# A change to a kernel

A Trainium2 kernel in raw Bass. Each change is traced through the code before it is run; then its result is given, and at the end why.

## The kernel

This version passes the check below. Parts that the changes do not touch are left out, as marked.

~~~python
from contextlib import ExitStack, contextmanager
import numpy as np
import concourse.bass as bass
from concourse import mybir
F32 = mybir.dt.float32
F32R = mybir.dt.float32r
I32 = mybir.dt.int32
U8 = mybir.dt.uint8
ALU = mybir.AluOpType
ACT = mybir.ActivationFunctionType
P = 128
F = 256
C = F // P
J = 4
B = J * P
# ... lines 16 to 23 left out
        self.N, self.E = nodes, edges
        self.NB = -(-nodes // B)
# ... lines 26 to 28 left out
        self.ET = -(-edges // P)
        self.EB = -(-self.ET // J)
# ... lines 31 to 37 left out
def mm3(pe, out, lhs, rhs, first, last):
    pe.matmul(out, lhs[0], rhs[0], start=first, stop=False)
    pe.matmul(out, lhs[0], rhs[1], start=False, stop=False)
    return pe.matmul(out, lhs[1], rhs[0], start=False, stop=last)
# ... lines 42 to 52 left out
def quarters(i):
    return tuple((4 * i + q, q) for q in range(4))
def batch_steps(engine, n, step, ahead):
    loops = (n - ahead) // 4
    for k in range(-4, 4):
        step(k, k % 4)
    with engine.Fori(1, loops) as i:
        for k, q in quarters(i):
            step(k, q)
    for k in range(4 * loops, n + 1):
        step(k, k % 4)
def batch_of(n):
    return lambda k: not isinstance(k, int) or 0 <= k < n
# ... lines 66 to 69 left out
def edges0(nc, A, K, S):
    with ExitStack() as c:
        used = c.enter_context(stage_semaphores(nc))
        def sb(name, shape, dt=F32):
            return c.enter_context(nc.sbuf_tensor(name, shape, dt))
        def sem(name):
            used.append(nc.alloc_semaphore(name))
            return used[-1]
# ... lines 78 to 83 left out
        raw_w0 = msg[:].rearrange("p a c e -> p (a c e)")[:, 0:3 * C * F].rearrange("p (n c o) -> p n c o", n=3, c=C)
        spare = S.EB % 4
        raw_m = attr[:, spare].rearrange("p c e -> p (c e)")[:, 0:(NBLK - M1) * P].rearrange("p (n o) -> p n o", o=P)
        wm_h, wm_l = sb("wm_h", [P, NBLK - M1, P], F32R), sb("wm_l", [P, NBLK - M1, P], F32R)
        rows, rows_h, rows_l = sb("rows", [4, F]), sb("rows_h", [4, F], F32R), sb("rows_l", [4, F])
        keep_h, keep_l = sb("keep_h", [4, 1]), sb("keep_l", [4, 1])
        dst_i, nxt_i = sb("dst_i", [P, S.TC], I32), sb("nxt_i", [P, S.TC], I32)
        prev_i = sb("prev_i", [P, S.TC], I32)
# ... lines 92 to 110 stand in the diff
        bases_full = [sem(f"e0_bases_full{q}") for q in range(3)]
        cont_full = sem("e0_cont_full")
# ... lines 113 to 119 stand in the diff
        block = c.enter_context(nc.Block())
        EB = S.EB
        @block.sync
        def _(sp):
# ... lines 124 to 132 left out
            sp.dma_start(run_i[:], A["dst_r"]).then_inc(run_full, 16)
# ... lines 134 to 137 left out
            load_attr(1)
            load_bases(0)
            sp.wait_ge(run_done, 1)
            sp.dma_start(A["cont"].rearrange("(t p) -> t p", p=P), run[:]).then_inc(run_kept, 16)
# ... lines 142 to 147 stand in the diff
            load_bases(1)
            load_attr(3)
            load_bases(2)
            sp.dma_start(rows[:], A["rel_rows"]).then_inc(wm_full, 16)
            sp.dma_start(K.b3[:], A["M_b3"].rearrange("(a f) -> a f", a=1).to_broadcast([P, F])).then_inc(wm_full, 16)
            for k in range(4, EB):
# ... lines 154 to 159 stand in the diff
        def _(pool):
            bound = pool.to_reg(S.N - 1)
            def gather(k):
                if k >= 3:
                    pool.wait_ge(turned, k - 2)
                for j in range(J):
                    t = k * J + j
                    pool.indirect_dma_start(
# ... lines 168 to 182 stand in the diff
                               pattern=[[-1, P]], channel_multiplier=1).then_inc(consts, 1)
            pool.wait_ge(src_full, 16)
# ... lines 185 to 200 stand in the diff
                pe.wait_ge(edge_full[k % 3], 64 * (k // 3 + 1))
                if k >= 2:
                    pe.wait_ge(added, k - 1)
                for cc in range(C):
# ... lines 205 to 218 left out
            def back(k):
                pe.wait_ge(scanned, k + 1)
                if k >= 1:
                    pe.wait_ge(kept, k)
# ... lines 223 to 226 left out
            pe.wait_ge(consts, 1)
# ... lines 228 to 230 left out
            for k in range(EB + 1):
                if k + 2 < EB:
                    turn(k + 2)
                if k < EB:
# ... lines 235 to 237 left out
            pe.wait_ge(gelu_done, EB)
            pe.wait_ge(mlp_done, 1)
            for ic in range(C):
                last = mm3(pe, pU[:, 0, 0:P], (wm_h[:, ic], wm_l[:, ic]), (hid_h[:, ic], hid_l[:, ic]), ic == 0, ic == C - 1)
            last.then_inc(product, 1)
            pe.wait_ge(mlp_done, 2)
# ... lines 244 to 250 stand in the diff
                at = slice(n * S.piece, (n + 1) * S.piece if n < EB - 1 else S.N)
                act.dma_start(A["y"][at, :], A["x"][at, :]).then_inc(K.copied, 16)
            def hi(k):
                act.wait_ge(added, k + 1)
                if k >= 1:
                    act.wait_ge(u_done, k)
                act.activation(e_h[:], attr[:, k % 4], ACT.Copy).then_inc(hi_done, 1)
# ... lines 258 to 266 left out
            def keep(k):
                act.wait_ge(backed, k + 1)
                act.activation(K.sums[:, k * J:(k + 1) * J], pS[:], ACT.Copy).then_inc(kept, 1)
# ... lines 270 to 273 left out
            for k in range(EB + 1):
                if k + 2 < EB:
                    copy(k + 2)
                if k + 1 < EB:
                    hi(k + 1)
                if k < EB:
# ... lines 280 to 283 left out
            for n, func in ((0, ACT.Sigmoid), (1, ACT.Tanh), (2, ACT.Sigmoid)):
                act.activation(gate[:, n], K.gate_b[:, n * C:(n + 1) * C], func).then_inc(gates_on, 1)
            act.wait_ge(cell_done, 1)
            act.activation(cell_t[:], cell[:], ACT.Tanh).then_inc(gates_on, 1)
# ... lines 288 to 294 stand in the diff
            link = sem("dve_link")
            def then(ins):
                nonlocal t
                t += 1
                ins.then_inc(link, 1)
                dve.wait_ge(link, t)
            def add(k):
                dve.wait_ge(turned, k + 1)
                dve.wait_ge(attr_full[k % 4], 16 * (k // 4 + 1))
                dve.tensor_tensor(out=attr[:, k % 4], in0=pT[k % 2][:], in1=attr[:, k % 4], op=ALU.add).then_inc(added, 1)
            def lo(k):
                dve.wait_ge(hi_done, k + 1)
                dve.tensor_tensor(out=e_l[:], in0=attr[:, k % 4], in1=e_h[:].bitcast(F32),
                                  op=ALU.subtract).then_inc(lo_done, 1)
# ... lines 309 to 312 left out
            def sums(k):
# ... lines 314 to 318 left out
                for cc in range(C):
                    start = msg[:, (k - 1) % 3, cc, B - 1:B] if k else 0.0
                    last = dve.tensor_tensor_scan(msg[:, k % 3, cc], cont[:, k * B:(k + 1) * B], msg[:, k % 3, cc], start,
                                                  ALU.mult, ALU.add)
                last.then_inc(scanned, 1)
            dve.wait_ge(run_full, 32)
            dve.tensor_tensor(out=run[:], in0=run_i[:], in1=before_i[:], op=ALU.is_equal).then_inc(run_done, 1)
            dve.wait_ge(w0_full, 16)
            dve.tensor_copy(K.w0_h[:], raw_w0).then_inc(w0_split, 1)
            dve.wait_ge(w0_split, 1)
            dve.tensor_tensor(out=K.w0_l[:], in0=raw_w0, in1=K.w0_h[:].bitcast(F32), op=ALU.subtract).then_inc(w0_split, 1)
            dve.wait_ge(w0_split, 2)
# ... lines 331 to 338 stand in the diff
            dve.tensor_scalar(out=K.dst_gather[:], in0=dst_i[:], scalar1=0, scalar2=None, op0=ALU.max)
            then(dve.tensor_copy(K.dst_f[:], dst_i[:]))
# ... lines 341 to 347 stand in the diff
                if k + 1 < EB:
                    lo(k + 1)
                message(k)
                sums(k)
            dve.wait_ge(cols_full, 16)
            dve.tensor_tensor(out=K.gate_b[:], in0=K.cols[:, 0:GATES * C], in1=K.cols[:, GATES * C:2 * GATES * C],
                              op=ALU.add).then_inc(biases, 1)
            dve.wait_ge(wm_full, 48)
            then(dve.tensor_copy(wm_h[:], raw_m))
            then(dve.tensor_tensor(out=wm_l[:], in0=raw_m, in1=wm_h[:].bitcast(F32), op=ALU.subtract))
            then(dve.tensor_copy(rows_h[:], rows[:]))
            then(dve.tensor_tensor(out=rows_l[:], in0=rows[:], in1=rows_h[:].bitcast(F32), op=ALU.subtract))
            then(dve.tensor_scalar(out=keep_l[:], in0=K.part[0:4], scalar1=2.0, scalar2=None, op0=ALU.is_ge))
            then(dve.tensor_scalar(out=keep_h[:], in0=K.part[0:4], scalar1=2.0, scalar2=None, op0=ALU.is_lt))
            then(dve.tensor_scalar(out=K.row_rel[:], in0=keep_l[:], scalar1=-2.0, scalar2=K.part[0:4, 0:1],
                                   op0=ALU.mult, op1=ALU.add))
            then(dve.tensor_scalar(out=rows_l[:], in0=rows_l[:], scalar1=keep_l[:, 0:1], scalar2=None, op0=ALU.mult))
            then(dve.scalar_tensor_tensor(out=K.rows[:], in0=rows_h[:].bitcast(F32), scalar=keep_h[:, 0:1],
                                          in1=rows_l[:], op0=ALU.mult, op1=ALU.add))
            dve.wait_ge(gates_on, 3)
            dve.tensor_tensor(out=cell[:], in0=gate[:, 0], in1=gate[:, 1], op=ALU.mult).then_inc(cell_done, 1)
            dve.wait_ge(gates_on, 4)
            dve.tensor_tensor(out=hid[:], in0=gate[:, 2], in1=cell_t[:], op=ALU.mult).then_inc(hid_done, 1)
            dve.wait_ge(hid_done, 1)
# ... lines 372 to 381 stand in the diff
    full = t[0:(S.NB - 1) * B, :].rearrange("(n p j) f -> n p (j f)", p=P, j=J)
    def at(k):
        if isinstance(k, int) and k == S.NB - 1:
            return t[S.last_node:S.N, :].rearrange("(p j) f -> p (j f)", j=J)
        return full[bass.ds(k, 1)].rearrange("o p f -> (o p) f")
# ... lines 387 to 391 left out
def bn_coefficients(sem, sb, K, which, stats, coef, name):
    mv, var, rstd, tmp = (sb(f"{name}_mv", [P, C, 2]), sb(f"{name}_var", [P, C]), sb(f"{name}_rstd", [P, C]),
                          sb(f"{name}_tmp", [P, 2, C]))
    step, var_ready, rstd_ready, ready = (sem(f"{name}_step"), sem(f"{name}_var_ready"), sem(f"{name}_rstd_ready"),
                                          sem(f"{name}_ready"))
    b, g, be = (K.bn[:, 3 * which + n] for n in range(3))
    def on_vector(dve):
        for cc in range(C):
            last = dve.bn_aggr(mv[:, cc], stats[:, cc].rearrange("p n s -> p (n s)"))
        last.then_inc(step, 1)
        dve.wait_ge(step, 1)
        dve.tensor_scalar(out=var[:], in0=mv[:, :, 1], scalar1=EPS, scalar2=None, op0=ALU.add).then_inc(var_ready, 1)
        dve.tensor_tensor(out=tmp[:, 0], in0=mv[:, :, 0], in1=b, op=ALU.add).then_inc(step, 1)
        dve.wait_ge(step, 2)
        dve.tensor_tensor(out=tmp[:, 1], in0=b, in1=tmp[:, 0], op=ALU.subtract)
        dve.wait_ge(rstd_ready, 1)
        dve.tensor_tensor(out=coef[:, 0], in0=g, in1=rstd[:], op=ALU.mult).then_inc(step, 1)
        dve.wait_ge(step, 3)
        dve.tensor_tensor(out=tmp[:, 0], in0=tmp[:, 1], in1=coef[:, 0], op=ALU.mult).then_inc(step, 1)
        dve.wait_ge(step, 4)
        dve.tensor_tensor(out=coef[:, 1], in0=tmp[:, 0], in1=be, op=ALU.add).then_inc(ready, 1)
# ... lines 413 to 416 left out
def dense1(nc, A, K, S):
    with ExitStack() as c:
        used = c.enter_context(stage_semaphores(nc))
        def sb(name, shape, dt=F32):
            return c.enter_context(nc.sbuf_tensor(name, shape, dt))
        def sem(name):
            used.append(nc.alloc_semaphore(name))
            return used[-1]
        y = sb("d1_y", [P, 4, J * F])
        y_h, y_l = sb("d1_y_h", [P, 2, C, B], F32R), sb("d1_y_l", [P, 2, C, B], F32R)
# ... lines 427 to 456 stand in the diff
            def turn(k, q):
                b = q % 2
                pe.wait_ge(full[q], 4 * (k - q) + 16)
                wait(pe, lo_done, k - 1)
                for cc in range(C):
                    for j in range(J):
                        at = j * F + cc * P
                        last = pe.transpose(pT[b][:, cc, j * P:(j + 1) * P], y[:, q, at:at + P], K.ident[:])
                last.then_inc(turned, 1)
            def multiply(k, q):
# ... lines 467 to 474 left out
                last.then_inc(product, 1)
# ... lines 476 to 485 left out
        def _(act):
            act.sem_inc(h_done, 2)
            def hi(k, b):
                act.wait_ge(turned, k + 1)
                wait(act, product, k)
                act.activation(y_h[:, b], pT[b][:], ACT.Copy).then_inc(hi_done, 1)
            def out(k, q):
                act.wait_ge(stats_done, k + 1)
                wait(act, stored[q], 4 * (k - q))
                act.activation(h[:, q].rearrange("p (c n) -> p c n", c=C), pH[q % 2][:], ACT.Copy).then_inc(h_done, 1)
            def halve(n):
                piece = K.sums[:, bass.ds(n * J, J)]
# ... lines 498 to 513 stand in the diff
            out(S.NB - 2, 0)
            out(S.NB - 1, 1)
        @block.vector
        def _(dve):
            def lo(k, b):
                dve.wait_ge(hi_done, k + 1)
                dve.tensor_tensor(out=y_l[:, b], in0=pT[b][:], in1=y_h[:, b].bitcast(F32), op=ALU.subtract).then_inc(lo_done, 1)
            def stats(k, b, tail=False):
                dve.wait_ge(product, k + 2)
                dve.sem_inc(past, 1)
# ... lines 524 to 540 left out
def dense2(nc, A, K, S):
    with ExitStack() as c:
        used = c.enter_context(stage_semaphores(nc))
        def sb(name, shape, dt=F32):
            return c.enter_context(nc.sbuf_tensor(name, shape, dt))
        def sem(name):
            used.append(nc.alloc_semaphore(name))
            return used[-1]
        h1 = sb("d2_h1", [P, 4, C * B])
# ... lines 550 to 553 left out
        full, stored = [sem(f"d2_full{n}") for n in range(4)], [sem(f"d2_stored{n}") for n in range(4)]
        added = [sem(f"d2_added{n}") for n in range(4)]
        relu_done, hi_done, lo_done, product, stats_done, h_done, dve_past = (
# ... lines 557 to 560 left out
        _, coef2_vector, coef2_pool = bn_coefficients(sem, sb, K, 1, K.stats2, K.coef2, "bn2")
        block = c.enter_context(nc.Block())
        loops = (S.NB - 2) // 4
        real = batch_of(S.NB)
        @block.sync
        def _(sp):
            def load_h1(k, q):
                sp.dma_start(h1[:, q], A["h1"][bass.ds(k, 1)].rearrange("o p f -> (o p) f")).then_inc(full[q], 16)
            for q in range(4):
                load_h1(q, q)
            def step(k, q):
                h1_next, h_now = (k + 6, k - 1) if isinstance(k, int) else (sp.snap(k + 6), sp.snap(k - 1))
                if real(k + 6) and real(k + 2):
                    sp.wait_ge(relu_done, k + 3)
                    load_h1(h1_next, (q + 2) % 4)
                if real(k - 1):
                    b = (q - 1) % 4
                    sp.wait_ge(h_done, k + 2)
                    sp.dma_start(A["h2"][bass.ds(h_now, 1)].rearrange("o p f -> (o p) f"), h[:, b]).then_inc(stored[b], 16)
            batch_steps(sp, S.NB, step, 7)
            for q in range(4):
                sp.wait_ge(stored[q], 16 * ((S.NB - 1 - q) // 4 + 1))
        @block.tensor
        def _(pe):
            pe.sem_inc(product, 1)
            def multiply(k, b):
                pe.wait_ge(lo_done, k + 1)
                pe.wait_ge(h_done, k + 1)
                for oc in range(C):
                    for ic in range(C):
                        cols = slice(oc * P, (oc + 1) * P)
                        last = mm3(pe, pH[b][:, oc], (K.w0_h[:, 2, ic, cols], K.w0_l[:, 2, ic, cols]),
                                   (r_h[:, b, ic], r_l[:, b, ic]), ic == 0, ic == C - 1)
                last.then_inc(product, 1)
            with pe.Fori(0, S.NB // 2) as i:
                for k, b in halves(i):
                    multiply(k, b)
        @block.scalar
        def _(act):
            act.sem_inc(h_done, 2)
            act.wait_ge(coef_ready, 1)
            def relu(k, q):
                act.wait_ge(full[q], 4 * (k - q) + 16)
                wait(act, lo_done, k - 1)
                for cc in range(C):
                    last = act.activation(r[:, q % 2, cc], h1[:, q, cc * B:(cc + 1) * B], ACT.Relu,
                                          bias=coef[:, 1, cc:cc + 1], scale=coef[:, 0, cc:cc + 1])
                last.then_inc(relu_done, 1)
            def out(k, q):
                act.wait_ge(stats_done, k + 1)
                wait(act, stored[q], 4 * (k - q))
                act.activation(h[:, q].rearrange("p (c n) -> p c n", c=C), pH[q % 2][:], ACT.Copy).then_inc(h_done, 1)
# ... lines 613 to 626 left out
        def _(pool):
            coef_pool(pool)
            bound = pool.to_reg(S.N - 1)
            for k in range(S.NB):
                if k >= 4:
                    pool.wait_ge(added[k % 4], 16 * (k // 4))
                pool.indirect_dma_start(
                    out=A["y"], out_offset=bass.IndirectOffsetOnAxis(ap=K.target[:, k:k + 1], axis=0),
                    in_=K.sums[:, k], in_offset=None, compute_op=ALU.add,
                    bounds_check=bound, oob_is_err=False).then_inc(added[k % 4], 16)
            coef2_pool(pool)
            for q in range(4):
                pool.wait_ge(added[q], 16 * ((S.NB - 1 - q) // 4 + 1))
        @block.vector
        def _(dve):
            coef_vector(dve)
            def parts(k, b):
                dve.wait_ge(relu_done, k + 1)
                wait(dve, product, k)
                dve.sem_inc(dve_past, 1)
                dve.tensor_copy(r_h[:, b], r[:, b]).then_inc(hi_done, 1)
                dve.wait_ge(hi_done, k + 1)
                dve.tensor_tensor(out=r_l[:, b], in0=r[:, b], in1=r_h[:, b].bitcast(F32), op=ALU.subtract).then_inc(lo_done, 1)
            def stats(k, b, tail=False):
                dve.wait_ge(product, k + 2)
                dve.sem_inc(dve_past, 1)
# ... lines 653 to 670 left out
            dve.sem_inc(dve_past, 1)
# ... lines 672 to 676 left out
def row_moments(dve, mv, stats, past, done):
    dve.sem_inc(past, 1)
# ... lines 679 to 681 left out
def dense3(nc, A, K, S):
    with ExitStack() as c:
        used = c.enter_context(stage_semaphores(nc))
        def sb(name, shape, dt=F32):
            return c.enter_context(nc.sbuf_tensor(name, shape, dt))
        def sem(name):
            used.append(nc.alloc_semaphore(name))
            return used[-1]
# ... lines 690 to 704 left out
        relu_done, turned, s_done, st1_done, st2_done, x1_done, x1_rest, u_done, o_done = (
# ... lines 706 to 710 left out
        block = c.enter_context(nc.Block())
        real = batch_of(S.NB)
# ... lines 713 to 716 left out
        def _(sp):
            rows = node_rows(A["y"], S)
            x1_rows, out_rows = node_rows(A["x1"], S), node_rows(A["out"], S)
            def load_h2(k, q):
                sp.dma_start(h2[:, q], A["h2"][bass.ds(k, 1)].rearrange("o p f -> (o p) f")).then_inc(h2_full[q], 16)
            def load_y(k, q):
                sp.dma_start(y[:, q], rows(k)).then_inc(y_full[q], 16)
# ... lines 724 to 730 left out
            def step(k, q):
                h2_next, y_next, x1_now, o_now = at(k + 8), at(k + 7), at(k + 1), at(k - 1)
                if real(k + 8) and real(k + 4):
                    sp.wait_ge(relu_done, k + 5)
                    load_h2(h2_next, q)
                if real(k + 7) and real(k + 3):
                    sp.wait_ge(s_done, k + 4)
                    load_y(y_next, (q + 3) % 4)
                if real(k + 1):
                    sp.wait_ge(x1_done, k + 2)
                    sp.wait_ge(x1_rest, k + 2)
                    b, some = (q + 1) % 4, fresh(k + 1)
                    sp.dma_start(x1_rows(x1_now)[some], x1[some, b].rearrange("p j f -> p (j f)")).then_inc(x1_out[b], 16)
                if real(k - 1):
                    sp.wait_ge(o_done, k)
                    b, some = (q - 1) % 4, fresh(k - 1)
                    sp.dma_start(out_rows(o_now)[some], o[some, b].rearrange("p j f -> p (j f)")).then_inc(o_out[b], 16)
# ... lines 748 to 752 left out
        def _(pe):
            def turn(k, b):
                pe.wait_ge(relu_done, k + 1)
                wait(pe, s_done, k - 1)
                for j in range(J):
                    for cc in range(C):
                        last = pe.transpose(pN[b][:, j, cc * P:(cc + 1) * P], r[:, b, cc, j * P:(j + 1) * P], K.ident[:])
                last.then_inc(turned, 1)
            turn(0, 0)
            turn(1, 1)
            with pe.Fori(0, (S.NB - 2) // 2) as i:
                for k, b in halves(i):
                    turn(k + 2, b)
        @block.scalar
        def _(act):
            def relu(k, q):
                act.wait_ge(h2_full[q], 4 * (k - q) + 16)
                wait(act, turned, k - 1)
                for cc in range(C):
                    last = act.activation(r[:, q % 2, cc], h2[:, q, cc * B:(cc + 1) * B], ACT.Relu,
                                          bias=K.coef2[:, 1, cc:cc + 1], scale=K.coef2[:, 0, cc:cc + 1])
                last.then_inc(relu_done, 1)
# ... lines 775 to 789 left out
            def step(k, q):
                if real(k + 1):
                    x1_part(k + 1, (q + 1) % 4)
                if real(k + 4):
                    relu(k + 4, q)
                if real(k - 1):
                    normed(k - 1, (q - 1) % 4)
# ... lines 797 to 799 left out
        def _(pool):
            def deviations(k, q):
                now = both(k)
                pool.wait_ge(mv_done, k + 4)
                pool.sem_inc(past, 1)
                pool.tensor_scalar(out=nm[:, q, now], in0=mv[:, q, now, 0], scalar1=-1.0, scalar2=None, op0=ALU.mult)
                pool.tensor_scalar(out=v[:, q, now], in0=mv[:, q, now, 1], scalar1=EPS, scalar2=None, op0=ALU.add).then_inc(v_done, 1)
                pool.wait_ge(v_done, k + 4)
                pool.tensor_tensor(out=rs[:, q, now], in0=v[:, q, now], in1=K.minus_half[:, now], op=ALU.pow).then_inc(rs_done, 1)
                pool.wait_ge(rs_done, k + 4)
                pool.tensor_tensor(out=nb[:, q, now], in0=nm[:, q, now], in1=rs[:, q, now], op=ALU.mult).then_inc(nb_done, 1)
            def add_base(k, q):
                pool.wait_ge(x1_done, k + 1)
                pool.wait_ge(x1_rest, k + 1)
                wait(pool, o_done, k - 3)
                wide = K.base[:].rearrange("p (o f) -> p o f", o=1).to_broadcast([P, J, F])
                pool.tensor_tensor(out=u[:, q], in0=x1[:, q], in1=wide, op=ALU.add).then_inc(u_done, 1)
            def step(k, q):
                if real(k + 1):
                    add_base(k + 1, (q + 1) % 4)
                if real(k + 3) or real(k):
                    deviations(k, q)
            batch_steps(pool, S.NB, step, 4)
        @block.vector
        def _(dve):
            def add(k, q):
# ... lines 826 to 839 left out
            def step(k, q):
                if real(k + 3):
                    add(k + 3, (q + 3) % 4)
                if real(k):
                    dve.wait_ge(u_done, k + 1)
                    row_stats(dve, st2[:, q], u[:, q], st2_done)
                if real(k + 1):
                    normed(k + 1, (q + 1) % 4)
                if real(k + 3):
                    dve.wait_ge(s_done, k + 4)
                    row_stats(dve, st1[:, q], s[:, (q + 3) % 4], st1_done)
                if real(k + 3) or real(k):
                    if real(k):
                        dve.wait_ge(st2_done, k + 1)
                    if real(k + 3):
                        dve.wait_ge(st1_done, k + 4)
                    dve.sem_inc(dve_past, 1)
                    for j in range(both(k).start, both(k).stop):
                        last = dve.bn_aggr(mv[:, q, j], st1[:, q, j] if j < J else st2[:, q, j - J])
                    last.then_inc(mv_done, 1)
# ... lines 860 to 864 left out
def edges1(nc, A, K, S):
    with ExitStack() as c:
        used = c.enter_context(stage_semaphores(nc))
        def sb(name, shape, dt=F32):
            return c.enter_context(nc.sbuf_tensor(name, shape, dt))
        def sem(name):
            used.append(nc.alloc_semaphore("e1_" + name))
            return used[-1]
# ... lines 873 to 904 left out
        rel_done, relu_done, mult_done, hid_hi, hid_lo = (sem(n) for n in
# ... lines 906 to 914 left out
        block = c.enter_context(nc.Block())
        EB = S.EB
        def real(k):
            return not isinstance(k, int) or 0 <= k < EB
        def steps(engine, step, ahead=2):
            for k in (-2, -1, 0):
                step(k, k % 2)
            loops = (EB - 1 - ahead) // 2
# ... lines 923 to 928 left out
        def _(sp):
            full = (EB - 1) * B
            def load(k, b):
                at = k if isinstance(k, int) else sp.snap(k)
                wait(sp, masked, k - 1)
                for t, src in ((dst_row, "dst"), (rel_row, "rel")):
                    sp.dma_start(t[:, b], A[src][0:full].rearrange("(b e) -> b e", e=B)[bass.ds(at, 1)]
                                 .to_broadcast([P, B])).then_inc(rows_full[b], 16)
            load(0, 0)
            load(1, 1)
            with sp.Fori(1, (EB - 1) // 2) as i:
                for k, b in halves(i):
                    load(k, b)
            sp.wait_ge(masked, EB - 2)
            for t, src in ((dst_row, "dst"), (rel_row, "rel")):
                sp.dma_start(t[:, 0, 0:S.tail_edges], A[src][full:S.E].rearrange("(a e) -> a e", a=1)
                             .to_broadcast([P, S.tail_edges])).then_inc(rows_full[0], 16)
        @block.gpsimd
        def _(pool):
            last_node = pool.to_reg(S.N - 1)
            def fetch(b, into, which, full):
                for j in range(J):
                    pool.indirect_dma_start(
                        out=into[:, b, j], out_offset=None, in_=A["x1"],
                        in_offset=bass.IndirectOffsetOnAxis(ap=idx[:, which, b, j:j + 1], axis=0),
                        bounds_check=last_node, oob_is_err=False).then_inc(full[b], 16)
# ... lines 955 to 958 left out
            def step(k, b):
# ... lines 960 to 970 left out
                if real(k + 1):
                    if not (isinstance(k, int) and k < 1):
                        pool.wait_ge(u_done, k)
                        pool.sem_inc(past, 1)
                    pool.tensor_copy(idx[:, 1, 1 - b], K.dst_gather[:, bass.ds((k + 1) * J, J)]).then_inc(idx_dst, 1)
                    pool.wait_ge(idx_dst, k + 2)
                    pool.sem_inc(past, 1)
                    fetch(1 - b, xd, 1, xd_full)
                if real(k - 1):
                    pool.wait_ge(mv_done, k)
                    pool.sem_inc(past, 1)
                    pool.tensor_scalar(out=v[:], in0=mv[:, :, 1], scalar1=EPS, scalar2=None, op0=ALU.add).then_inc(v_done, 1)
                    pool.wait_ge(v_done, k)
                    pool.tensor_tensor(out=rs[:], in0=v[:], in1=K.minus_half[:, 0:J], op=ALU.pow).then_inc(rs_done, 1)
                if real(k + 4):
                    pool.wait_ge(turned, k + 3)
                    pool.sem_inc(past, 1)
                    fetch_src(k + 4, b)
                if real(k - 1):
                    if not (isinstance(k, int) and k < 3):
                        pool.wait_ge(o_out[1 - b], (k - 1 - (1 - b)) * 32)
                        pool.sem_inc(past, 1)
                    pool.tensor_copy(idx[:, 2, 1 - b], K.target[:, bass.ds((k - 1) * J, J)]).then_inc(idx_out, 1)
                    pool.wait_ge(idx_out, k)
                    pool.sem_inc(past, 1)
                    pool.wait_ge(o_done, k)
                    pool.sem_inc(past, 1)
                    for j in range(J):
                        pool.indirect_dma_start(
                            out=A["out"], out_offset=bass.IndirectOffsetOnAxis(ap=idx[:, 2, 1 - b, j:j + 1], axis=0),
                            in_=o[:, 1 - b, j], in_offset=None, bounds_check=last_node,
                            oob_is_err=False).then_inc(o_out[1 - b], 16)
            def fetch_src(k, b):
                pool.tensor_copy(idx[:, 0, b], K.src[:, bass.ds(k * J, J)]).then_inc(idx_src, 1)
                pool.wait_ge(idx_src, k + 1)
                pool.sem_inc(past, 1)
# ... lines 1007 to 1010 left out
            for b in range(2):
                pool.wait_ge(o_out[b], 64 * ((EB - 1 - b) // 2 + 1))
        @block.tensor
        def _(pe):
# ... lines 1015 to 1021 left out
            def relation(k, r):
                pe.wait_ge(xt_lo, k + 1)
                for oc in range(C):
                    if r or not (isinstance(k, int) and k == 0):
                        pe.wait_ge(relu_done, C * (2 * k + r - 1) + oc + 1)
# ... lines 1027 to 1042 left out
            def segment_sums(k, b):
                pe.wait_ge(msg_done, k + 1)
                pe.wait_ge(xt_lo, min(k + 2, EB) if isinstance(k, int) else k + 2)
# ... lines 1046 to 1070 left out
            def mlp2(k):
                pe.wait_ge(m1_lo, k + 1)
                mm3(pe, pG[:, 1], (K.wl_h[:, M2], K.wl_l[:, M2]), (m1p[0][:], m1p[1][:]), True, True).then_inc(m2_done, 1)
            def mlp3(k):
                pe.wait_ge(m2_lo, k + 1)
                pe.wait_ge(msg_done, min(k + 2, EB) if isinstance(k, int) else k + 2)
# ... lines 1077 to 1080 left out
            def step(k, b):
                if real(k + 1):
                    relation(k + 1, 0)
                if real(k - 1):
                    mlp2(k - 1)
                if real(k + 1):
                    relation(k + 1, 1)
                if real(k):
                    gates(k, 0)
                if real(k - 1):
                    mlp3(k - 1)
                if real(k):
                    gates(k, 1)
                if real(k + 2):
                    turn(k + 2, b)
                if real(k):
                    gates(k, 2)
                if real(k + 1):
                    second_layer(k + 1, 1 - b)
                if real(k):
                    mlp1(k)
                if real(k + 1):
                    segment_sums(k + 1, 1 - b)
            steps(pe, step)
        @block.scalar
        def _(act):
            def relation(k, r):
                wait(act, m_done, k)
                for cc in range(C):
                    act.wait_ge(rel_done, C * (2 * k + r) + cc + 1)
                    act.activation(hid[r][:, cc], pR[:, cc], ACT.Relu,
                                   bias=K.rel_b[:, r * C + cc:r * C + cc + 1]).then_inc(relu_done, 1)
# ... lines 1113 to 1115 left out
            def gates(k, g, func):
                for cc in range(C):
                    act.wait_ge(gate_done, C * (GATES * k + g) + cc + 1)
                    act.activation(gate[g][:, cc], pG[:, cc], func,
                                   bias=K.gate_b[:, g * C + cc:g * C + cc + 1]).then_inc(gate_on, 1)
            def step(k, b):
# ... lines 1122 to 1127 left out
                if real(k - 1):
                    act.wait_ge(m2_done, k)
                    wait(act, y_done, k - 1)
                    act.activation(m2[:], pG[:, 1], ACT.Relu, bias=K.m_b[:, 1:2]).then_inc(m2_on, 1)
# ... lines 1132 to 1154 left out
                if real(k + 1):
                    act.wait_ge(m_done, k + 2)
                    wait(act, sum_done, k + 1)
                    act.activation(msg[:], pM[:], ACT.Relu).then_inc(msg_done, 1)
                if real(k):
                    act.wait_ge(m1_done, k + 1)
                    act.activation(m1[:], pG[:, 0], ACT.Relu, bias=K.m_b[:, 0:1]).then_inc(m1_on, 1)
# ... lines 1162 to 1165 left out
        def _(dve):
            def low(parts, whole, hi_done, lo_done, count):
                dve.wait_ge(hi_done, count)
                dve.tensor_tensor(out=parts[1][:], in0=whole, in1=parts[0][:].bitcast(F32), op=ALU.subtract).then_inc(lo_done, 1)
            def masks(k, b):
# ... lines 1171 to 1173 left out
                rows = dst_row[:, b].rearrange("p (j e) -> p j e", j=J)
# ... lines 1175 to 1193 left out
            def step(k, b):
                if real(k):
                    for cc in range(C):
                        dve.wait_ge(agg_hi, C * k + cc + 1)
                        dve.tensor_tensor(out=aggp[1][:, cc], in0=agg[:, cc], in1=aggp[0][:, cc].bitcast(F32),
                                          op=ALU.subtract).then_inc(agg_lo, 1)
                if real(k - 1):
                    low(m2p, m2[:], m2_hi, m2_lo, k)
                if real(k - 1):
# ... lines 1203 to 1205 left out
                    dve.tensor_tensor(out=u[:], in0=pM[:], in1=xd[:, 1 - b], op=ALU.add).then_inc(u_done, 1)
# ... lines 1207 to 1243 left out
            steps(dve, step)
class Persistent:
    def __init__(self, nc, c, S):
        def sb(name, shape, dt=F32):
            return c.enter_context(nc.sbuf_tensor("k_" + name, shape, dt))
        self.ident = sb("ident", [P, P])
        self.w0_h, self.w0_l = sb("w0_h", [P, 3, C, F], F32R), sb("w0_l", [P, 3, C, F], F32R)
        self.rows, self.row_rel = sb("rows", [4, F], F32R), sb("row_rel", [4, 1])
        self.src, self.dst_gather = sb("src", [P, S.TC], I32), sb("dst_gather", [P, S.TC], I32)
        self.target = sb("target", [P, S.TC], I32)
# ... lines 1254 to 1259 stand in the diff
        self.rel_b, self.m_b = self.cols[:, 12:16], self.cols[:, 16:18]
        self.bn = self.cols[:, 18:30].rearrange("p (n c) -> p n c", c=C)
        self.b_pre = self.cols[:, 30:32]
        self.b3, self.base = sb("b3", [P, F]), sb("base", [P, F])
        self.copied = c.enter_context(nc.semaphore("copied"))
        self.wl_full = c.enter_context(nc.semaphore("wl_full"))
def build(nc, A, nodes, edges):
    S = Shapes(nodes, edges)
    for name, shape in (("y", (S.N, F)), ("x1", (S.N, F)),
# ... lines 1269 to 1274 stand in the diff
        K = Persistent(nc, c, S)
        with sb("sums", [P, S.TC, F]) as K.sums:
            edges0(nc, A, K, S)
            with sb("stats", [P, C, S.NB, 6]) as K.stats, sb("stats2", [P, C, S.NB, 6]) as K.stats2:
# ... lines 1279 to 1285 left out
def laid_out(i):
    E = i["src"].shape[0]
    S = Shapes(i["x"].shape[0], E)
# ... lines 1289 to 1295 left out
    dst_r = dst.reshape(S.TC, P)
    before = np.concatenate([np.full(1, -5, np.int32), dst[:-1]]).reshape(S.TC, P)
    after = np.concatenate([dst[1:], np.full(1, -1, np.int32)]).reshape(S.TC, P)
# ... lines 1299 to 1303 left out
    wt += [W_ih[rows, chunks[ic]].T for ic in range(C) for rows in gate_chunks]
    wt += [W1[:, chunks[ic]].T for ic in range(C)] + [W2.T] + [W3[chunks[oc]].T for oc in range(C)]
    cols = [i[n][rows].reshape(P, 1) for n in ("L1_gnn_b_ih", "L1_gnn_b_hh") for rows in gate_chunks]
    cols += [columns(i["L1_gnn_b_rel"][r]) for r in range(2)]
    cols += [columns(i["L1_gnn_" + n]) for n in ("b1", "b2")]
    cols += [columns(i["L0_gnn_" + n]) for n in ("b1", "g1", "be1", "b2", "g2", "be2", "b_pre")]
# ... lines 1310 to 1315 stand in the diff
        "wt": np.stack(wt, 1), "cols": np.concatenate(cols, 1),
        "rel_rows": np.concatenate([i["L1_gnn_b_rel"]] * 2, 0),
    }
def kernel(**inputs):
# ... lines 1320 to 1322 left out
    arrays, A = {}, {}
    for name, value in laid_out({n: np.asarray(v) for n, v in inputs.items()}).items():
        a = np.ascontiguousarray(value)
        arrays[f"in_{name}"] = a
        A[name] = nc.dram_tensor(f"in_{name}", a.shape, mybir.dt.from_np(a.dtype), kind="ExternalInput").ap()
    nodes, edges = inputs["x"].shape[0], inputs["src"].shape[0]
    A["out"] = nc.dram_tensor("out_0", (nodes, F), F32, kind="ExternalOutput").ap()
    build(nc, A, nodes, edges)
    return run_bass_kernel_spmd(nc, [arrays], core_ids=[0]).results[0]["out_0"]
~~~

## The check

Each version is built for the chip and then run in the instruction-level simulator with its race detector on. The run must end, and the outputs must be finite and agree with the reference within bounds. A version can fail by a data race, a semaphore race, a deadlock, NaN or inf, wrong values, a read of memory that it has not written, or a refusal by the build. The simulator fills memory that was never written with NaN and refuses most reads of bytes that still belong to an earlier tile.

## Change 1, to the kernel above

~~~diff
--- before.py
+++ after.py
@@ -92,19 +92,21 @@
         run_i, before_i = sb("run_i", [S.TC, P], I32), sb("before_i", [S.TC, P], I32)
         run = sb("run", [S.TC, P], U8)
         slot = sb("slot", [P, S.TC], I32)
+        first_i, end_i = sb("first_i", [S.NB, S.ET], I32), sb("end_i", [S.NB, 1], I32)
+        end, starts_in = sb("end", [S.NB, 1]), sb("starts_in", [S.NB, S.ET])
+        count, need = sb("count", [S.NB, 1]), sb("need", [S.NB, 1], I32)
         slot_f, differs, pick = sb("slot_f", [P, S.TC]), sb("differs", [P, S.TC]), sb("pick", [P, S.TC])
         gate = sb("gate", [P, GATES, C])
         cell, cell_t, hid = sb("cell", [P, C]), sb("cell_t", [P, C]), sb("hid", [P, C])
         hid_h, hid_l = sb("hid_h", [P, C, P], F32R), sb("hid_l", [P, C, P], F32R)
         a1, a1h, a1l = sb("a1", [P, P]), sb("a1h", [P, P], F32R), sb("a1l", [P, P], F32R)
-        a2, a2h, a2l = sb("a2", [P, P]), sb("a2h", [P, P], F32R), sb("a2l", [P, P], F32R)
         pT = [c.enter_context(nc.psum_tensor(f"pT{n}", [P, C, B], F32)) for n in range(2)]
         pU = c.enter_context(nc.psum_tensor("pU", [P, C, B], F32))
         pS = c.enter_context(nc.psum_tensor("pS", [P, J, F], F32))
         src_full, run_full, index_full, w0_full, cols_full, wm_full = (
             sem("e0_src_full"), sem("e0_run_full"), sem("e0_index_full"), sem("e0_w0_full"), sem("e0_cols_full"), sem("e0_wm_full"))
-        consts, zeroed, tables, run_done, run_kept = (
-            sem("e0_consts"), sem("e0_zeroed"), sem("e0_tables"), sem("e0_run"), sem("e0_run_kept"))
+        consts, zeroed, run_done, run_kept = (
+            sem("e0_consts"), sem("e0_zeroed"), sem("e0_run"), sem("e0_run_kept"))
         w0_split, piece_full = sem("e0_w0_split"), sem("e0_piece_full")
         edge_full = [sem(f"e0_edge_full{q}") for q in range(3)]
         attr_full = [sem(f"e0_attr_full{q}") for q in range(4)]
@@ -113,7 +115,7 @@
         turned, added, hi_done, lo_done, u_done, gelu_done = (
             sem("e0_turned"), sem("e0_added"), sem("e0_hi"), sem("e0_lo"), sem("e0_u"), sem("e0_gelu"))
         msg_done, scanned, backed, kept = sem("e0_msg"), sem("e0_scanned"), sem("e0_backed"), sem("e0_kept")
-        landed = [sem(f"e0_landed{q}") for q in range(8)]
+        need_done, need_kept = sem("e0_need"), sem("e0_need_kept")
         biases, cell_done, hid_done, gates_on, mlp_done, relu_done, product = (
             sem("e0_biases"), sem("e0_cell"), sem("e0_hid"), sem("e0_gates_on"), sem("e0_mlp"), sem("e0_relu"),
             sem("e0_product"))
@@ -142,6 +144,7 @@
             sp.dma_start(dst_i[:], A["dst_t"]).then_inc(index_full, 16)
             sp.dma_start(nxt_i[:], A["next_t"]).then_inc(index_full, 16)
             sp.dma_start(prev_i[:], A["tile_before"]).then_inc(index_full, 16)
+            sp.dma_start(first_i[:], A["tile_first"]).then_inc(index_full, 16)
             sp.wait_ge(run_kept, 16)
             sp.dma_start(cont[:], A["cont"].rearrange("(a e) -> a e", a=1).to_broadcast([P, S.TC * P])).then_inc(cont_full, 16)
             load_attr(2)
@@ -154,6 +157,10 @@
                 load_attr(k)
                 load_bases(k - 1)
             load_bases(EB - 1)
+            sp.wait_ge(need_done, 1)
+            sp.dma_start(A["need"].rearrange("(n o) -> n o", o=1), need[:]).then_inc(need_kept, 16)
+            sp.wait_ge(need_kept, 16)
+            sp.dma_start(K.need[:], A["need"].rearrange("(o n) -> o n", o=1)).then_inc(need_kept, 16)
             sp.wait_ge(lo_done, EB - 3)
             sp.dma_start(raw_m, A["wt"][:, M1:NBLK]).then_inc(wm_full, 16)
         @block.gpsimd
@@ -168,15 +175,6 @@
                         out=edge[:, k % 3, j], out_offset=None, in_=A["x"],
                         in_offset=bass.IndirectOffsetOnAxis(ap=K.src[:, t:t + 1], axis=0),
                         bounds_check=bound, oob_is_err=False).then_inc(edge_full[k % 3], 16)
-            def scatter(t):
-                if t % J == 0:
-                    pool.wait_ge(kept, t // J + 1)
-                if t >= 8:
-                    pool.wait_ge(landed[t % 8], 16 * (t // 8))
-                pool.indirect_dma_start(
-                    out=A["y"], out_offset=bass.IndirectOffsetOnAxis(ap=K.target[:, t:t + 1], axis=0),
-                    in_=K.sums[:, t], in_offset=None, compute_op=ALU.add,
-                    bounds_check=bound, oob_is_err=False).then_inc(landed[t % 8], 16)
             pool.memset(K.ident[:], 0.0).then_inc(zeroed, 1)
             pool.wait_ge(zeroed, 1)
             pool.affine_select(out=K.ident[:], in_=K.ident[:], compare_op=ALU.not_equal, fill=1.0, base=0,
@@ -185,16 +183,11 @@
             for k in range(3):
                 gather(k)
             pool.iota(slot[:], pattern=[[P, S.TC]], base=S.N, channel_multiplier=1).then_inc(consts, 1)
+            pool.iota(end_i[:], pattern=[[0, 1]], base=B, channel_multiplier=B).then_inc(consts, 1)
             pool.iota(K.part_i[:], pattern=[[0, 1]], base=0, channel_multiplier=1).then_inc(consts, 1)
             pool.memset(K.minus_half[:], -0.5).then_inc(consts, 1)
             for k in range(3, EB):
                 gather(k)
-            pool.wait_ge(tables, 1)
-            pool.wait_ge(K.copied, 16 * EB)
-            for t in range(S.ET):
-                scatter(t)
-            for q in range(8):
-                pool.wait_ge(landed[q], 16 * ((S.ET - 1 - q) // 8 + 1))
         @block.tensor
         def _(pe):
             def turn(k):
@@ -244,7 +237,7 @@
             mm3(pe, pU[:, 0, 0:P], (wm_h[:, M2 - M1], wm_l[:, M2 - M1]), (a1h[:], a1l[:]), True, True).then_inc(product, 1)
             pe.wait_ge(mlp_done, 3)
             w3_h, w3_l = (w[:, M3 - M1:M3 - M1 + C].rearrange("p b o -> p (b o)") for w in (wm_h, wm_l))
-            mm3(pe, pU[:, 0, 0:F], (a2h[:], a2l[:]), (w3_h, w3_l), True, True).then_inc(product, 1)
+            mm3(pe, pU[:, 0, 0:F], (a1h[:], a1l[:]), (w3_h, w3_l), True, True).then_inc(product, 1)
         @block.scalar
         def _(act):
             def copy(n):
@@ -288,7 +281,7 @@
             act.wait_ge(product, 1)
             act.activation(a1[:], pU[:, 0, 0:P], ACT.Relu, bias=K.m_b[:, 0:1]).then_inc(relu_done, 1)
             act.wait_ge(product, 2)
-            act.activation(a2[:], pU[:, 0, 0:P], ACT.Relu, bias=K.m_b[:, 1:2]).then_inc(relu_done, 1)
+            act.activation(a1[:], pU[:, 0, 0:P], ACT.Relu, bias=K.m_b[:, 1:2]).then_inc(relu_done, 1)
         @block.vector
         def _(dve):
             t = 0
@@ -331,8 +324,8 @@
             add(0)
             lo(0)
             add(1)
-            dve.wait_ge(consts, 4)
-            dve.wait_ge(index_full, 48)
+            dve.wait_ge(consts, 5)
+            dve.wait_ge(index_full, 64)
             dve.tensor_copy(K.part[:], K.part_i[:])
             dve.tensor_copy(slot_f[:], slot[:])
             dve.tensor_copy(K.prev[:], prev_i[:])
@@ -341,7 +334,11 @@
             then(dve.tensor_tensor(out=differs[:], in0=dst_i[:], in1=nxt_i[:], op=ALU.not_equal))
             then(dve.tensor_tensor(out=pick[:], in0=K.dst_f[:], in1=slot_f[:], op=ALU.subtract))
             then(dve.tensor_tensor(out=pick[:], in0=pick[:], in1=differs[:], op=ALU.mult))
-            dve.tensor_tensor(out=K.target[:], in0=pick[:], in1=slot_f[:], op=ALU.add).then_inc(tables, 1)
+            dve.tensor_tensor(out=K.target[:], in0=pick[:], in1=slot_f[:], op=ALU.add)
+            then(dve.tensor_copy(end[:], end_i[:]))
+            then(dve.tensor_scalar(out=starts_in[:], in0=first_i[:], scalar1=end[:, 0:1], scalar2=None, op0=ALU.is_lt))
+            then(dve.tensor_reduce(out=count[:], in_=starts_in[:], axis=mybir.AxisListType.X, op=ALU.add))
+            dve.tensor_scalar(out=need[:], in0=count[:], scalar1=1.0, scalar2=None, op0=ALU.max).then_inc(need_done, 1)
             for k in range(EB):
                 if k + 2 < EB:
                     add(k + 2)
@@ -372,10 +369,10 @@
             wide = hid[:].rearrange("p (c o) -> p c o", o=1).to_broadcast([P, C, P])
             then(dve.tensor_copy(hid_h[:], wide))
             dve.tensor_tensor(out=hid_l[:], in0=wide, in1=hid_h[:].bitcast(F32), op=ALU.subtract).then_inc(mlp_done, 1)
-            for n, (a, h, l) in enumerate(((a1, a1h, a1l), (a2, a2h, a2l))):
+            for n in range(2):
                 dve.wait_ge(relu_done, n + 1)
-                then(dve.tensor_copy(h[:], a[:]))
-                dve.tensor_tensor(out=l[:], in0=a[:], in1=h[:].bitcast(F32), op=ALU.subtract).then_inc(mlp_done, 1)
+                then(dve.tensor_copy(a1h[:], a1[:]))
+                dve.tensor_tensor(out=a1l[:], in0=a1[:], in1=a1h[:].bitcast(F32), op=ALU.subtract).then_inc(mlp_done, 1)
             dve.wait_ge(product, 3)
             then(dve.tensor_tensor(out=K.base[:], in0=pU[:, 0, 0:F], in1=K.b3[:], op=ALU.add))
 def node_rows(t, S):
@@ -427,30 +424,44 @@
         h = sb("d1_h", [P, 4, C * B])
         pT = [c.enter_context(nc.psum_tensor(f"d1_pT{n}", [P, C, B], F32)) for n in range(2)]
         pH = [c.enter_context(nc.psum_tensor(f"d1_pH{n}", [P, C, B], F32)) for n in range(2)]
+        added, landed = [sem(f"d1_added{n}") for n in range(4)], sem("d1_landed")
         full, stored = [sem(f"d1_full{n}") for n in range(4)], [sem(f"d1_stored{n}") for n in range(4)]
         turned, hi_done, lo_done, product, stats_done, h_done, past = (
             sem("d1_turned"), sem("d1_hi"), sem("d1_lo"), sem("d1_product"), sem("d1_stats"), sem("d1_h_done"),
             sem("d1_past"))
         block = c.enter_context(nc.Block())
         loops = (S.NB - 2) // 4
-        real = batch_of(S.NB)
         @block.sync
         def _(sp):
             rows = node_rows(A["y"], S)
-            for q in range(4):
-                sp.dma_start(y[:, q], rows(q)).then_inc(full[q], 16)
-            def step(k, q):
-                y_next, h_now = (k + 5, k - 1) if isinstance(k, int) else (sp.snap(k + 5), sp.snap(k - 1))
-                if real(k + 5) and real(k + 1):
+            def load_y(k):
+                needed = sp.value_load(K.need[0:1, k:k + 1], min_val=1, max_val=S.ET)
+                sp.wait_ge(landed, needed)
+                sp.dma_start(y[:, k % 4], rows(k)).then_inc(full[k % 4], 16)
+            for k in range(4):
+                load_y(k)
+            for k in range(-1, S.NB + 1):
+                if 4 <= k + 5 < S.NB:
                     sp.wait_ge(turned, k + 2)
-                    sp.dma_start(y[:, (q + 1) % 4], rows(y_next)).then_inc(full[(q + 1) % 4], 16)
-                if real(k - 1):
-                    b = (q - 1) % 4
+                    load_y(k + 5)
+                if 1 <= k:
                     sp.wait_ge(h_done, k + 2)
-                    sp.dma_start(A["h1"][bass.ds(h_now, 1)].rearrange("o p f -> (o p) f"), h[:, b]).then_inc(stored[b], 16)
-            batch_steps(sp, S.NB, step, 6)
+                    sp.dma_start(A["h1"][k - 1], h[:, (k - 1) % 4]).then_inc(stored[(k - 1) % 4], 16)
             for q in range(4):
                 sp.wait_ge(stored[q], 16 * ((S.NB - 1 - q) // 4 + 1))
+        @block.gpsimd
+        def _(pool):
+            bound = pool.to_reg(S.N - 1)
+            pool.wait_ge(K.copied, 16 * S.EB)
+            for t in range(S.ET + 4):
+                if t >= 4:
+                    pool.wait_ge(added[t % 4], 16 * (t // 4))
+                    pool.sem_inc(landed, 1)
+                if t < S.ET:
+                    pool.indirect_dma_start(
+                        out=A["y"], out_offset=bass.IndirectOffsetOnAxis(ap=K.target[:, t:t + 1], axis=0),
+                        in_=K.sums[:, t], in_offset=None, compute_op=ALU.add,
+                        bounds_check=bound, oob_is_err=False).then_inc(added[t % 4], 16)
         @block.tensor
         def _(pe):
             pe.sem_inc(product, 1)
@@ -498,16 +509,22 @@
                 act.activation(piece, piece, ACT.Copy, scale=-0.5)
             hi(0, 0)
             hi(1, 1)
-            halve(0)
             for k in (1, 2, 3):
                 hi(k + 1, (k + 1) % 2)
                 out(k - 1, k - 1)
-            with act.Fori(1, loops) as i:
-                halve(i)
+            late = loops - S.EB // 3
+            with act.Fori(1, late) as i:
                 for k, q in quarters(i):
                     hi(k + 1, (q + 1) % 2)
                     out(k - 1, (q - 1) % 4)
-            for n in range(loops, S.EB):
+            act.wait_ge(landed, S.ET)
+            with act.Fori(late, loops) as i:
+                for k, q in quarters(i):
+                    hi(k + 1, (q + 1) % 2)
+                    out(k - 1, (q - 1) % 4)
+                    if q:
+                        halve(3 * i - 3 * late + q - 1)
+            for n in range(S.EB // 3 * 3, S.EB):
                 halve(n)
             hi(S.NB - 1, 1)
             out(S.NB - 3, 3)
@@ -1254,6 +1271,7 @@
         self.dst_f = sb("dst_f", [P, S.TC])
         self.prev = sb("prev", [P, S.TC])
         self.part_i, self.part = sb("part_i", [P, 1], I32), sb("part", [P, 1])
+        self.need = sb("need", [1, S.NB], I32)
         self.minus_half = sb("minus_half", [P, 2 * J])
         self.cols = sb("cols", [P, COLS])
         self.gate_b, self.coef2 = sb("gate_b", [P, GATES * C]), sb("coef2", [P, 2, C])
@@ -1269,6 +1287,7 @@
                         ("h1", (S.NB, P, C * B)), ("h2", (S.NB, P, C * B))):
         A[name] = nc.dram_tensor(f"scratch_{name}", shape, F32, kind="Internal").ap()
     A["cont"] = nc.dram_tensor("scratch_cont", (S.TC * P,), U8, kind="Internal").ap()
+    A["need"] = nc.dram_tensor("scratch_need", (S.NB,), I32, kind="Internal").ap()
     with ExitStack() as c:
         def sb(name, shape, dt=F32):
             return nc.sbuf_tensor("k_" + name, shape, dt)
@@ -1310,6 +1329,7 @@
     return {
         "x": i["x"], "rel": i["edge_type_2"], "dst": i["dst"], "M_b3": i["L1_gnn_b3"],
         "src_t": edges_to(i["src"], 0).reshape(S.TC, P).T, "dst_t": dst_r.T, "next_t": after.T,
+        "tile_first": np.broadcast_to(dst_r[0:S.ET, 0], (S.NB, S.ET)),
         "tile_before": np.broadcast_to(before[:, 0], (P, S.TC)), "dst_r": dst_r, "before_r": before,
         "attr_t": turned(i["edge_attr_256"]), "bases_t": turned(i["edge_attr_256_n2"]),
         "w0": np.stack([i["L0_gnn_" + n].reshape(C, P, F).transpose(1, 0, 2) for n in ("W_pre", "W1", "W2")], 1),
~~~

### Trace

1. The hunks, in diff order.
   - `edges0` declarations add `first_i, end_i, end, starts_in, count, need`. They drop `a2*`, `tables` and `landed`, and add `need_done, need_kept`.
   - SP loads `first_i`, so `index_full` totals 64. After `load_bases(EB - 1)` it writes `need` to `A["need"]`, then reads it back into `K.need`.
   - Pool loses `scatter` and its waits, and gains the `end_i` iota.
   - PE and ACT reuse `a1*` for the second MLP layer.
   - DVE waits `consts` 5 and `index_full` 64, computes `need`, and no longer increments `tables`.
   - `dense1` SP becomes an unrolled loop using `value_load` and `wait_ge(landed, needed)`. A new Pool block does the scatter there. ACT moves the halving.
   - `Persistent` gains `K.need`; DRAM `need` and the input `tile_first` are added.

2. `consts` now comes from affine_select, slot, end_i, part_i and minus_half, which is 5. `index_full` comes from dst, nxt, prev and first, 4 × 16 = 64. Both match their waits. `tile_first` is [NB, ET], the shape of `first_i`.

3. The value of `need`: `end_i` for partition k is 512 + 512k. `starts_in` marks tiles whose first dst is below that, and the reduce counts them. Runs are emitted at their last edge, so the tile holding a target below `end` also starts below `end`. The count therefore covers batch k, provided the edges are sorted. The floor of 1 forces at least one landing, which also implies the Pool wait on `K.copied`. Each DVE link is closed by `then`. The `K.target` write has no increment, but the next `then` waits on a later instruction of that strict FIFO engine.

4. Does reusing `a1` destroy a live operand? ACT rewrites `a1` after `product` 2. PE reaches that only after `mlp_done` 2, by which point DVE has read `a1` for both halves. DVE rewrites `a1h` after `relu_done` 2, which follows `product` 2, so the second matmul group has read the old halves. The third group waits `mlp_done` 3. All three reuses are ordered.

5. Dense1 Pool: t=0..3 issue scatters 0..3. At t=4 it waits `added[0]` >= 16, so scatter 0 has landed, and makes `landed` 1. At t=9 it waits `added[1]` >= 32, so scatter 5 has landed, and `landed` is 6. At t=ET+3 scatter ET-1 has landed and `landed` is ET. Each `added` semaphore has one DMA in flight, so partial increments cannot mix. The last four waits drain every scatter before the stage ends. Pool waits on nothing downstream, so this opens no cycle.

6. Dense1 SP: k=-1 waits `turned` 1 and loads batch 4 into slot 0, freed by batch 0. For k=1 it waits `turned` 3, loads batch 6 into slot 2, waits `h_done` 3 and stores batch 0; `h_done` starts at 2, so 3 is batch 0. At k=NB it stores NB-1 after `h_done` NB+2. These counts match the PE and ACT sides.

7. Halving: ACT waits `landed` ET before any `halve`, so the scatter DMAs have finished reading `K.sums`. In the second Fori, i=late gives pieces 0, 1, 2 for q=1, 2, 3. The last trip ends at 3·(EB//3)-1, and the Python loop starts at `EB // 3 * 3`. Every piece is halved once. Whether `late` is above 1 depends on sizes not printed.

8. Do the scatters race with the `y` loads? The load for batch k waits until all tiles with targets below (k+1)·512 have landed, and later scatters address higher rows or dropped slots. By actual rows the accesses are disjoint, provided `needed` is right. That makes the read of `K.need` the deciding access.

9. Who orders that read? The writer is
   `sp.dma_start(K.need[:], A["need"].rearrange("(o n) -> o n", o=1)).then_inc(need_kept, 16)`,
   which takes `need_kept` from 16 to 32. The only wait is `sp.wait_ge(need_kept, 16)`, placed before that DMA is issued, and it covers only the DRAM write. After it SP waits `lo_done`, issues `raw_m`, and its block ends. `need_kept` is a new name, and no other added line mentions it. No unchanged omitted line can name it either.

10. Could another event cover the DMA? DVE waits `wm_full` 48, which includes the later `raw_m` DMA from the same SP queue. The Trainium skill's DMA page says completion is not FIFO per issuing engine, so that semaphore proves nothing about an earlier DMA. The end of the block joins engine streams, and SP merely issued the DMA; `dense1` and `dense2` wait explicitly for their stores (`stored[q]`, `added[q]`) before ending. `dense1` then starts with `sp.value_load(K.need[0:1, k:k + 1], ...)` at k=0, with nothing before it that waits on the write. SP program order does not order a DMA's landing before a later SP read.

11. The same missing wait leaves an increment of `need_kept` outstanding when the stage's semaphores are retired. The body of `stage_semaphores` is left out, so whether a clear meets it cannot be shown. The rest of `dense1` closes on paper.

12. Weighing: the pair, DMA write of `K.need` against `value_load` of `K.need`, lacks a wait for `need_kept` 32 on every schedule, even though the data would usually have landed in time. A report on the semaphore clear is the nearest alternative. The forecast is a data race on `K.need` in SBUF.

Verdict before the run: it fails with a data race (chance of passing: 12 in 100).

### Result

The version failed with a semaphore race.

~~~text
SemaphoreRace: Pool (I-1838) clears semaphore 136:e0_need_kept from 32 to 0 but is not ordered after these increments of it, which may then land after it:
  SP (I-163) (incremented it to 32)
~~~

## Trying a fix

Steps 9 and 11 found this fault. Semaphore 136, `e0_need_kept`, reaches 32 through SP's I-163, the load of `K.need`; Pool's I-1838 clears it with only 16 waited for. SP needs a wait for 32 before its block ends, which also orders the first `value_load`.

~~~diff
--- before.py
+++ after.py
@@ -164,4 +164,5 @@
             sp.wait_ge(lo_done, EB - 3)
             sp.dma_start(raw_m, A["wt"][:, M1:NBLK]).then_inc(wm_full, 16)
+            sp.wait_ge(need_kept, 32)
         @block.gpsimd
         def _(pool):
~~~

Both transfers of `need` raise `need_kept` to exactly 32, and the first is waited for before the second is issued, so the new wait can be met and covers every increment. It follows the issue of `raw_m`, so it withholds nothing from DVE and closes no cycle. The remaining risk is a later fault hidden so far: `y` loads beside accumulating scatters, or the split loops and `late` in `dense1`. Their printed counts and rows agree, so a pass is likely. Chance of passing: 85 in 100.

The patched version passed the check.

The run confirms that the semaphore race is gone; the patched version was not run on a chip. The added wait cures the fault and keeps the whole change. It gives up only SP leaving `edges0` before the small `K.need` load has landed. The printed code shows no second place to mend. The `y` loads beside the scatters and the split loops passed with the rest, but were not tested alone.

## Why change 1 failed

The deciding rule is the message's: a clear must be ordered after every increment. Joining the engines' streams at the end of a block does not cover a DMA that SP has only issued. Before the change `need_kept` did not exist, and SP's similar write of `A["cont"]` was met by `sp.wait_ge(run_kept, 16)`.

Harm on a chip is not run and unclear. The Trainium skill's DMA page asks for a wait on the first DMA's own semaphore and says the same queue is no substitute. Yet it also says an engine's increment lands only after that engine's earlier writes. The later `raw_m` load spans 128 partitions, so 16 engines, and DVE waits for all of it through `wm_full` 48. By that sentence the `K.need` DMA had probably landed.

The trace in hindsight. Steps 9 and 10 found the missing wait. Step 11 then set the clear aside: "whether a clear meets it cannot be shown", and step 12 ranked it below the race on `K.need`. The printed lines were enough to expect it: `used = c.enter_context(stage_semaphores(nc))` opens each stage, and every `sem()` is appended to `used`, so the stage's exit is the likely place for its semaphores to be retired. In program order that exit comes before the first `value_load` of `dense1`. Step 12 weighed certainty but not program position.

Step 10 also overreached: "that semaphore proves nothing about an earlier DMA". The page's example is a later DMA on fewer engines than the earlier one. `raw_m` uses 16, where the page's own account of strongly ordered increments points the other way.

The counts in steps 2, 5, 6 and 7 stand on a recount. The trace named the read race on `K.need` as its main fault; the patched version does not have it.

To carry over. When a change adds a DMA increment to a semaphore owned by a stage, see that every increment is ordered before the stage's clear, for example by a wait for the full count inside that stage. If nothing orders one of them, expect the clear at the stage's end to be reported before any later stage's read of the data.
